# A change to a kernel

A Trainium2 kernel in raw Bass. Each change is traced through the code before it is run; then its result is given, and at the end why.

## The inputs

The reference program's inputs, by name, type and shape:

~~~text
x: float32 [32, 128, 128]
ctx_1024: float32 [32, 120, 128]
fside_BxSxS2_0: float32 [32, 128, 120]
mask_1x1xSxS2_bk0: bool [1, 1, 128, 120]
mask_BxS2_bf0: bool [32, 120]
g_xattn: float32 [2]
g_ffn: float32 [2]
L0_xattn_w_q: float32 [128, 128]
L0_xattn_w_k: float32 [128, 128]
L0_xattn_w_v: float32 [128, 128]
L0_xattn_w_o: float32 [128, 128]
L0_ffn_gate_w: float32 [64, 128]
L0_ffn_gate_b: float32 [64]
L0_ffn_w1: float32 [64, 88, 128]
L0_ffn_w2: float32 [64, 128, 88]
L0_ffn_w3: float32 [64, 88, 128]
L0_ffn_ws1: float32 [176, 128]
L0_ffn_ws2: float32 [128, 176]
L0_ffn_ws3: float32 [176, 128]
L1_xattn_in_proj_weight: float32 [384, 128]
L1_xattn_in_proj_bias: float32 [384]
L1_xattn_out_w: float32 [128, 128]
L1_xattn_out_b: float32 [128]
L1_xattn_head_scales: float32 [16]
L1_ffn_Wr: float32 [128, 8]
L1_ffn_W1: float32 [8, 128, 512]
L1_ffn_b1: float32 [8, 512]
L1_ffn_W2: float32 [8, 512, 128]
L1_ffn_b2: float32 [8, 128]
~~~

## The kernel

This version passes the check below. Parts that the changes do not touch are left out, as marked.

~~~python
from contextlib import ExitStack
import concourse.bass as bass
from concourse import mybir
F32 = mybir.dt.float32
BF16 = mybir.dt.bfloat16
F32R = mybir.dt.float32r
U32 = mybir.dt.uint32
I32 = mybir.dt.int32
U8 = mybir.dt.uint8
ALU = mybir.AluOpType
ACT = mybir.ActivationFunctionType
AX = mybir.AxisListType
B, S, D = 32, 128, 128
KV = 120
H, DK = 16, 8
G = 4
N = B * S
E0, K0, CAP, I0 = 64, 6, 64, 88
SI = 2 * I0
E1, I1 = 8, 512
# ... lines 21 to 30 left out
PAY1 = D + E1
class Steps:
    def __init__(self, eng, sem, per_batch, b, base=0):
        self.eng, self.sem, self.per_batch, self.b, self.k, self.base = eng, sem, per_batch, b, 0, base
    def then(self, instruction, apart=False):
        self.k += 1
        instruction.then_inc(self.sem, 1)
        value = self.b * self.per_batch + self.k + self.base
        if apart:
            Apart.wait(self.eng, self.sem, value)
        else:
            self.eng.wait_ge(self.sem, value)
    def note(self, instruction):
        self.k += 1
        instruction.then_inc(self.sem, 1)
# ... lines 46 to 79 left out
def on(i, offset):
    if isinstance(i, int):
        return i + offset if 0 <= i + offset < B else None
    return i + offset
# ... lines 84 to 102 left out
    return x.rearrange("p (r j d) -> p r j d", r=G, j=G)
def setup_block(nc, t, d, sem, ps):
    loaded, gates = (sem(x) for x in ("weights_loaded", "gates_ready"))
# ... lines 106 to 113 stand in the diff
        (t.gateT, d.gateT),
    ]
    t.later = later = [
        (t.gb, d.gb.partition_broadcast(128)), (t.outb, d.outb.partition_broadcast(128)), (t.wq_in[1], d.wqT1), (t.wk_in[1], d.wkT1), (t.padT_u8, d.padT), (t.pad_u8, d.pad.partition_broadcast(128)),
# ... lines 118 to 123 left out
    with nc.Block() as block:
# ... lines 125 to 134 left out
        def _(pe):
            pe.wait_ge(perm_made, 1)
            nc.tensor.matmul(ps[0][:, 0:2], t.perm[:], t.qkvb[:, 0:2], start=True, stop=True).then_inc(permuted, 1)
        @block.gpsimd
        def _(pool):
            c = Steps(pool, consts, 0, 0)
            select = lambda out, op, fill, base, pattern, cm: c.then(nc.gpsimd.affine_select(
                out=out, in_=out, compare_op=op, fill=fill, base=base, pattern=pattern, channel_multiplier=cm))
            for tile in (t.ident, t.identb):
                c.then(nc.gpsimd.memset(tile[:], 0.0))
# ... lines 145 to 152 stand in the diff
            t.consts_made = c.k
            t.value_bias_made, t.out_bias_made = 5, 11
# ... lines 155 to 161 stand in the diff
                tile, src = tokens(q)
                act.dma_start(tile, src).then_inc(t.tokens_loaded, 16)
        @block.vector
        def _(dve):
            c = Chain(dve)
            c.then(nc.vector.memset(t.Vb[:], 0.0))
            c.then(nc.vector.memset(with_ones(t.Vb[:])[:, :, DK:DK + 1], 1.0))
            dve.wait_ge(loaded, n_first)
# ... lines 170 to 176 stand in the diff
            nc.vector.tensor_copy(grouped(t.perm[:]), by_group(t.ident[:])).then_inc(perm_made, 1)
            dve.wait_ge(permuted, 1)
            c.then(nc.vector.tensor_copy(t.qkb[:], ps[0][:, 0:2]))
            c.then(nc.vector.tensor_scalar(t.qbs[:], t.qkb[:, 0:1], -DK ** -0.5, None, ALU.mult))
            dve.wait_ge(gates, 1)
            c.end()
def attention_block(nc, L, t, d, sem_, ps):
    def sem(name):
        return sem_(f"{name}_{L}")
    ev = Named()
    ev.ctx_loaded = t.ctx_loaded if L == 0 else sem("ctx_loaded")
    ev.rows_stored = sem("rows_stored")
    ev.stats1 = sem("stats1")
    ev.xn = sem("xn")
    ev.xT = sem("xT")
    ev.xTc = sem("xTc")
    ev.qkv = sem("qkv")
    ev.q_kept = sem("q_kept")
    ev.k_heads = sem("k_heads")
    ev.k_kept = sem("k_kept")
    ev.v_kept = sem("v_kept")
    ev.scores = sem("scores")
    ev.mins = sem("mins")
    ev.exped = sem("exped")
    ev.turned = sem("turned")
    ev.pt_dve = sem("pt_dve")
    ev.pt_act = sem("pt_act")
    ev.pv = sem("pv")
    ev.out = sem("out")
    ev.proj = sem("proj")
    ev.resid = sem("resid")
    ev.stats2 = sem("stats2")
    ev.xn2 = sem("xn2")
# ... lines 210 to 215 stand in the diff
    ev.v0, ev.v1, ev.v4, ev.p1, ev.p2 = t.chains
    base = (lambda per_batch0: 0) if L == 0 else (lambda per_batch0: B * per_batch0)
    if L == 0:
        ev.shares = sem("shares")
        ev.v5 = sem("choice_chain")
        ev.xkept = sem("xkept")
        ev.sel = sem("sel")
        ev.sel_kept = sem("sel_kept")
        ev.cleared = sem("choices_cleared")
    else:
        ev.rstd1 = sem("rstd1")
        ev.bias_loaded = sem("bias_loaded")
        ev.bias_parts = sem("bias_parts")
        ev.p0 = sem("p0")
        ev.p3 = sem("p3")
        ev.y_loaded = sem("expert_rows_loaded")
        ev.ysum = sem("ysum")
        ev.y_used = sem("y_used")
        ev.outb = sem("outb")
        ev.sums_cleared = sem("sums_cleared")
    wq, wk, wv, wo = t.wqT[L], t.wkT[L], t.wvT[L], t.woT[L]
    sc_w = E0 if L == 0 else E1
    M, PV, TB, SC = ps[0], ps[1], ps[2:4], ps[4:8]
    xT_ps, xT2_ps = M[:, 0:S], M[:, S:2 * S]
    q_ps, k_ps, v_ps = M[:, 0:S], M[:, S:S + KV], M[0:KV, S + KV:S + KV + D]
    lg_ps = M[:, S + KV + D:S + KV + D + sc_w]
# ... lines 242 to 245 left out
    def used(eng, event, value):
        if not isinstance(value, int) or value > 0:
            eng.wait_ge(event, value)
    def heads(bank):
        return bank[:, 0:G * KV].rearrange("p (j k) -> p j k", j=G)
    with nc.Block() as block:
        @block.sync
        def _(sp):
# ... lines 254 to 263 left out
            def clear_sums(b):
                sp.dma_start(row(d.sums, b).rearrange("p (x c) -> p x c", x=2),
                             t.zeros[:, 0:4 * D].unsqueeze(1).broadcast_to([S, 2, 4 * D])).then_inc(ev.sums_cleared, 16)
# ... lines 267 to 270 left out
            def store_rows(b, v):
                Apart.wait(sp, ev.payload, b + 1)
                if L == 0:
                    Apart.wait(sp, ev.shares, b + 1)
                    used(sp, ev.rows_stored, 16 * b)
                    sp.dma_start(row(d.rows0, b), t.payload[:, v, 0:PAY0]).then_inc(ev.rows_stored, 16)
                else:
                    used(sp, ev.rows_stored, 16 * b)
                    sp.dma_start(row(d.rows, b), t.payload[:, v, 0:PAY1]).then_inc(ev.rows_stored, 16)
# ... lines 280 to 306 left out
        def _(pe):
            def transpose_x(b, u):
                pe.wait_ge(ev.xn, b + 1)
                nc.tensor.transpose(xT_ps, t.xn[:, u, :], t.ident[:]).then_inc(ev.xT, 1)
            def transpose_x2(b, v):
                pe.wait_ge(ev.xn2, b + 1)
                nc.tensor.transpose(xT2_ps, t.payload[:, v, 0:D], t.ident[:]).then_inc(ev.xT2, 1)
            def project(b, u):
                pe.wait_ge(ev.xTc, b + 1)
                pe.wait_ge(ev.ctx_loaded, 16 * (b + 1))
                nc.tensor.matmul(q_ps, wq[:], t.xnT[:, u, :], start=True, stop=True)
                nc.tensor.matmul(k_ps, wk[:], t.ctx[:, u, :], start=True, stop=True)
                nc.tensor.matmul(v_ps, t.ctx[:, u, :], wv[:], start=True, stop=True).then_inc(ev.qkv, 1)
            def logits(b, u):
                router = t.gateT if L == 0 else t.wrT
                nc.tensor.matmul(lg_ps, t.xT2[:, u, :], router[:], start=True, stop=True).then_inc(ev.logits, 1)
# ... lines 323 to 330 left out
            def scores(b, u):
                Apart.wait(pe, ev.q_kept, b + 1)
                Apart.wait(pe, ev.k_heads, b + 1)
                for r in range(G):
                    rows = slice(32 * r, 32 * r + 32)
                    nc.tensor.matmul(heads(SC[r]), t.qf[rows, u, :], t.Km[rows, u, :, :],
# ... lines 337 to 365 stand in the diff
                for j in range(G):
                    mm = nc.tensor.matmul(pv_ps[32 * j:32 * j + 32, S * (r // 2):S * (r // 2) + S],
# ... lines 368 to 371 left out
            def project_out(b, u):
                pe.wait_ge(ev.out, b + 1)
                if L == 0 and isinstance(b, int) and b == BIAS_AT:
# ... lines 375 to 391 stand in the diff
                    values(before, (k + 3) % 4, 2)
                if here is not None:
                    turn(here, 0)
                if after is not None:
# ... lines 396 to 412 stand in the diff
                    biases(after, w, 2)
                if before is not None:
                    project_out(before, w)
                if after is not None:
                    biases(after, w, 3)
                    scores(after, w)
            pipelined(pe, step)
        @block.scalar
# ... lines 421 to 428 stand in the diff
                nc.scalar.activation(t.Kf[:, u, :], k_ps, ACT.Identity, bias=kb).then_inc(ev.k_kept, 1)
                nc.scalar.activation(t.qf[:, u, :], q_ps, ACT.Identity, bias=qb,
                                     scale=-DK ** -0.5).then_inc(ev.q_kept, 1)
                used(act, ev.pv, G * (b - 3))
# ... lines 433 to 440 stand in the diff
                for j in range(G):
                    e = nc.scalar.activation(t.P[:, r, j, :], heads(SC[r])[:, j, :], ACT.Exp,
                                             bias=t.mx[:, G * r + j:G * r + j + 1], scale=-1.0)
                e.then_inc(ev.exped, 1)
            def keep_turned(b, r):
                if L == 0:
                    act.wait_ge(ev.turned, G * b + r + 1)
                    used(act, ev.pv, G * (b - 1) + r + 1)
                    nc.scalar.activation(t.PT[0:KV, r, :], TB[r % 2][0:KV, :], ACT.Copy).then_inc(ev.pt_act, 1)
                else:
                    Apart.wait(act, ev.turned, G * b + r + 1)
                    Apart.wait(act, ev.pv, G * (b - 1) + r + 1)
                    nc.scalar.activation(t.PT[0:KV, r, :], TB[r % 2][0:KV, :], ACT.Copy,
                                         scale=at_col(t.kept, b)).then_inc(ev.pt_act, 1)
            def copy_x(b, u):
                act.wait_ge(ev.xT, b + 1)
                used(act, ev.qkv, b - 1)
                nc.scalar.activation(t.xnT[:, u, :], xT_ps, ACT.Copy).then_inc(ev.xTc, 1)
            def copy_x2(b, u):
                used(act, ev.logits, b - 1)
# ... lines 461 to 495 stand in the diff
            def rstd(b, u, k, stats, stepsem, v=None):
                Apart.wait(pool, stats, b + 1)
                queries0 = L == 0 and k == 0
                c = Steps(pool, stepsem, 4 if queries0 else 1 if k == 0 else 3, b, base(4 if k == 0 else 3))
                c.then(nc.gpsimd.tensor_scalar(t.rs[:, k, u, :], t.mv[:, k, u, 1:2], EPS, None, ALU.add))
# ... lines 501 to 516 left out
                nc.gpsimd.tensor_tensor(normed, normed, t.rstd[:, k, u, :].broadcast_to([128, D]), ALU.mult).then_inc(made, 1)
# ... lines 518 to 528 left out
            def head_keys(n, w):
                pool.wait_ge(ev.k_kept, n + 1)
                used(pool, ev.scores, G * (n - 1))
                nc.gpsimd.tensor_tensor(t.Km[:, w, :, :], t.Kf[:, w, :].unsqueeze(1).broadcast_to([D, G, KV]),
                                        t.kmask[:].unsqueeze(2).broadcast_to([D, G, KV]),
                                        ALU.mult).then_inc(ev.k_heads, 1)
            def expert_sum(m, u):
# ... lines 536 to 540 left out
                c.then(nc.gpsimd.tensor_tensor(t.ysum[:, u, :], t.yrows[:, u, 0:D], t.yrows[:, u, D:2 * D], ALU.add))
                nc.gpsimd.tensor_tensor(t.ysum[:, u, :], t.ysum[:, u, :], t.yrows[:, u, 2 * D:3 * D],
                                        ALU.add).then_inc(ev.ysum, 1)
                c.end()
            def add_out_bias(n):
                Apart.wait(pool, ev.xn, n + 1)
# ... lines 547 to 554 stand in the diff
                Apart.wait(pool, ev.xT2c, p + 1)
                nc.gpsimd.tensor_copy(at(t.XT, p), t.xT2[:, u, :]).then_inc(ev.xkept, 1)
            const = Steps(pool, t.constants, 0, 0)
            const.k = t.consts_made
            def select(out, op, fill, offset, pattern, cm):
                const.then(nc.gpsimd.affine_select(out=out, in_=out, compare_op=op, fill=fill, base=offset,
                                                   pattern=pattern, channel_multiplier=cm))
# ... lines 562 to 671 left out
        def _(dve):
            ve = nc.vector
            def first_stats(b, k, event, c):
                used(dve, event, b)
                if k == 1 or L == 0:
                    used(dve, ev.xn if k == 0 else ev.xn2, b - 1)
                c.note(ve.bn_stats(t.st[:, k, :], at(t.X, b)))
            def last_stats(u, k, event, c):
                c.settle(apart=True)
                ve.bn_aggr(t.mv[:, k, u, :], t.st[:, k, :]).then_inc(event, 1)
            def stats(b, u, k, event, c):
                first_stats(b, k, event, c)
                last_stats(u, k, event, c)
            def add_experts(m, u):
                Apart.wait(dve, ev.ysum, m + 1)
                ve.scalar_tensor_tensor(at(t.X, m), t.ysum[:, u, :], ffn_gate, at(t.X, m), ALU.mult,
                                        ALU.add).then_inc(ev.y_used, 1)
            def experts_added(m):
                Apart.wait(dve, ev.y_used, m + 1)
            def norm1(n, u, c):
# ... lines 692 to 694 left out
                ve.tensor_scalar(t.xn[:, u, :], at(t.X, n), t.mv[:, 0, u, 0:1], t.rstd[:, 0, u, :],
                                 ALU.subtract, ALU.mult).then_inc(ev.xn, 1)
            def head_min(i, r):
                dve.wait_ge(ev.scores, G * i + r + 1)
                ve.tensor_reduce(t.mx[:, G * r:G * r + G], heads(SC[r]), AX.X, ALU.min).then_inc(ev.mins, 1)
            def keep_turned(i, r):
                dve.wait_ge(ev.turned, G * i + r + 1)
                used(dve, ev.pv, G * (i - 1) + r + 1)
                if L == 0:
                    ve.tensor_copy(t.PT[0:KV, r, :], TB[r % 2][0:KV, :]).then_inc(ev.pt_dve, 1)
                else:
                    ve.tensor_scalar(t.PT[0:KV, r, :], TB[r % 2][0:KV, :], at_col(t.kept, i), None,
                                     ALU.mult).then_inc(ev.pt_dve, 1)
# ... lines 708 to 724 left out
            def residual(p, u):
                dve.wait_ge(ev.proj, p + 1)
                if L == 1:
                    dve.wait_ge(ev.outb, p + 1)
                elif isinstance(p, int) and p == BIAS_AT:
                    dve.wait_ge(t.constants, t.consts_made + t.out_bias_made)
# ... lines 731 to 750 stand in the diff
            def fence0(c):
                c.settle(apart=True)
                c.note(ve.memset(t.top8[:, K0:8], BIG))
            def mark0(p, c):
                c.settle(apart=True)
                c.note(ve.match_replace(t.marked[:], t.top8[:], t.biased[:], BIG))
            def choose0(p, u, c):
                c.settle()
                used(dve, ev.sel_kept, p - 1)
                ve.tensor_tensor(t.sel[:, u, :], t.marked[:], t.biased[:], ALU.not_equal).then_inc(ev.sel, 1)
            def number0(p, u, v, c):
# ... lines 762 to 770 stand in the diff
                u, w = k % 2, (k + 1) % 2
                here, before, routed, chosen = on(i, 0), on(i, -1), on(i, -4), None if draining(i) else on(i, -5)
                s0 = None if on(i, 3) is None else Steps(dve, ev.v0, 1, on(i, 3), base(1))
                s1 = None if before is None else Steps(dve, ev.v1, 4, before, base(4))
                s4 = None if routed is None else Steps(dve, ev.v4, 2, routed, base(2))
                s5 = None if chosen is None else Steps(dve, ev.v5, 3, chosen)
                if here is not None:
                    for r in range(G):
                        head_min(here, r)
# ... lines 780 to 786 stand in the diff
                    keep_turned(here, 0)
                if s5 is not None:
                    mark0(chosen, s5)
                if s1 is not None:
                    turn_values(before, s1)
# ... lines 792 to 795 left out
                if s0 is not None:
                    if isinstance(i, int) and i == 1:
                        dve.wait_ge(t.tokens_loaded, 16 * 7)
                    first_stats(on(i, 3), 0, ev.stats1, s0)
                if s1 is not None:
                    divide(s1)
                if s0 is not None:
# ... lines 803 to 822 stand in the diff
                if draining(i, 1) and routed is not None:
                    now = Steps(dve, ev.v5, 3, routed)
                    top0(routed, now)
                    fence0(now)
                    mark0(routed, now)
                    choose0(routed, u, now)
                    number0(routed, u, k, now)
                    now.end()
            def step(i, k):
# ... lines 832 to 835 left out
                here, before = on(i, 0), on(i, -1)
                held = isinstance(i, int) and i == -1
                s0 = None if on(i, 3) is None or held else Steps(dve, ev.v0, 1, on(i, 3), base(1))
                s1 = None if before is None else Steps(dve, ev.v1, 4, before, base(4))
                s4 = None if on(i, -4) is None else Steps(dve, ev.v4, 2, on(i, -4), base(2))
                if here is not None:
# ... lines 842 to 848 stand in the diff
                    keep_turned(here, 0)
                if s1 is not None:
                    turn_values(before, s1)
                if isinstance(i, int) and i == 0:
                    first = Steps(dve, ev.v0, 1, 2, base(1))
# ... lines 854 to 864 left out
                if s0 is not None:
                    experts_added(on(i, 3))
                    first_stats(on(i, 3), 0, ev.stats1, s0)
                if s1 is not None:
                    divide(s1)
                if s0 is not None:
# ... lines 871 to 888 stand in the diff
            pipelined(dve, step)
def experts0_block(nc, t, d, sem, ps):
# ... lines 891 to 930 left out
    with nc.Block(no_gpsimd_drain=True) as block:
# ... lines 932 to 972 left out
        def _(pe):
# ... lines 974 to 999 left out
            def project(b):
                if b == 0:
                    pe.wait_ge(l_cumb, 3)
                else:
                    pe.wait_ge(s_zadd, b)
                pe.wait_ge(s_u, 2 * b + 2)
                for k in range(T4):
                    for c in range(2):
                        mm = nc.tensor.matmul(Z[:, D * k:D * k + D], t.uT[:, c, S * k:S * k + S],
                                              t.ws2T[:, c, :], start=(c == 0), stop=(c == 1))
                mm.then_inc(s_z, 1)
# ... lines 1011 to 1072 left out
        def _(act):
# ... lines 1074 to 1081 left out
            for g in range(NG):
# ... lines 1083 to 1085 left out
                nc.scalar.activation(t.xpT[:, g % 2, :], TP[:, :], ACT.Copy).then_inc(r_Tc, 1)
# ... lines 1087 to 1094 left out
        def _(dve):
            ve = nc.vector
            c = Chain(dve)
            def gated(b, half):
# ... lines 1099 to 1102 left out
                ve.tensor_tensor(t.uT[:, half, :], pair(n)[1][0:I0, :], t.silu[:, n % 2, :], ALU.mult).then_inc(s_u, 1)
            def add_shared(b):
                dve.wait_ge(s_z, b + 1)
                rows = t.X[:, T4 * b:T4 * b + T4, :].rearrange("p k d -> p (k d)")
                ve.scalar_tensor_tensor(rows, Z[:, :], t.gate[:, 1:2], rows, ALU.mult, ALU.add).then_inc(s_zadd, 1)
# ... lines 1108 to 1112 left out
            def keep_counts(j):
                ve.tensor_tensor(t.cumb[:, 4 * j:4 * j + 4, 0:128], CUM[j][:].rearrange("p (q s) -> p q s", q=4),
                                 t.tile_first[:, 4 * j:4 * j + 4].unsqueeze(2).broadcast_to([128, 4, 128]),
                                 ALU.add).then_inc(l_cumb, 1)
# ... lines 1117 to 1131 left out
            def count(n):
                dve.wait_ge(l_pick, n + 1)
                for h in range(2):
                    bank = PICK[:, 129 * h:129 * h + 129]
                    ve.tensor_scalar(t.place_junk[:, 2 * (n % 3) + h, :], bank[:, 0:128], t.place_rank[:], bank[:, 128:129],
                                     ALU.is_le, ALU.add,
                                     accum_out=t.place_tokf[:, 2 * n + h:2 * n + h + 1]).then_inc(l_counted, 1)
# ... lines 1139 to 1210 left out
def choice_block(nc, t, d, sem, ps):
# ... lines 1212 to 1216 left out
    with nc.Block() as block:
# ... lines 1218 to 1244 left out
        def _(pool):
            c = Steps(pool, p_step, 0, 0)
            for h in range(2):
                c.then(nc.gpsimd.memset(t.to_tiles[:, h, :], 0.0))
                v = t.to_tiles[:, h, :].rearrange("p (g r) -> p g r", g=4)
                c.then(nc.gpsimd.affine_select(out=v, in_=v, compare_op=ALU.not_equal, fill=1.0, base=-64 * h,
                                               pattern=[[-16, 4], [0, 32]], channel_multiplier=1))
        @block.vector
        def _(dve):
# ... lines 1254 to 1270 left out
            def find_bits(k):
# ... lines 1272 to 1280 left out
                s.then(ve.tensor_scalar(t.enough[:], ps[1][:, 0:3], float(K1), 0.0, ALU.is_ge, ALU.add,
                                        accum_out=t.pair[:]))
# ... lines 1283 to 1298 left out
            for h in range(2):
                thr = t.thr[:, h:h + 1].bitcast(F32)
                c.note(ve.tensor_scalar(t.gt[:, h, :], t.sT[:, h, :], thr, 0.0, ALU.is_gt, ALU.add,
                                        accum_out=t.cnt[:, h:h + 1]))
                c.note(ve.tensor_scalar(t.eq[:, h, :], t.sT[:, h, :], thr, 0.0, ALU.is_equal, ALU.add,
                                        accum_out=t.cnt2[:, h:h + 1]))
# ... lines 1305 to 1327 left out
def experts1_block(nc, t, d, sem, ps):
# ... lines 1329 to 1333 left out
    ev = Named()
    ev.oh = sem("moe_oh")
    ev.counted = sem("moe_counted")
    ev.picked = sem("moe_picked")
    ev.listed = sem("moe_listed")
    ev.placing = sem("moe_placing")
    ev.gathered = [sem(f"moe_gathered{u}") for u in range(2)]
    ev.placed = [sem(f"moe_placed{u}") for u in range(2)]
    ev.turned = sem("moe_turned")
    ev.turned_copied = sem("moe_turned_copied")
    ev.hidden = sem("moe_hidden")
    ev.gelu = sem("moe_gelu")
    ev.out = sem("moe_out")
    ev.scaled = sem("moe_scaled")
    ev.weights = sem("moe_weights")
    ev.sums = [sem(f"moe_sums_loaded{q}") for q in range(PARTS)]
    ev.summed = sem("moe_summed")
    ev.stored = sem("moe_stored")
    ev.v_y = sem("moe_v_y")
    ev.gate_ready = sem("moe_gate_ready")
# ... lines 1354 to 1361 left out
    with nc.Block() as block:
# ... lines 1363 to 1449 left out
        def _(act):
# ... lines 1451 to 1456 left out
            def gelu(e, s):
                for c in range(C1):
                    act.wait_ge(ev.hidden, 8 * e + 4 * s + c + 1)
                    later(act, ev.out, 2 * e + s - 1)
                    nc.scalar.activation(t.ge[:, s, c, :], HB[c][:, :], ACT.Gelu,
                                         bias=t.b1x[:, e % 2, c:c + 1]).then_inc(ev.gelu, 1)
# ... lines 1463 to 1495 left out
        def _(dve):
# ... lines 1497 to 1505 left out
            def ranges(e, half):
# ... lines 1507 to 1509 left out
                ve.scalar_tensor_tensor(t.oh[:, part], t.slotno[:, part], t.lasts[:, e:e + 1], t.oh[:, part], ALU.is_lt,
                                        ALU.mult).then_inc(ev.oh, 1)
            def count(e, half):
                for k in range(HALF * half, HALF * half + HALF):
                    dve.wait_ge(ev.picked, NT * e + k + 1)
                    ve.tensor_scalar(t.junk2[:, k % 2, :], TB[k % 2][:, 0:128], t.rank[:, k:k + 1],
                                     TB[k % 2][:, 128:129], ALU.is_le, ALU.add,
                                     accum_out=t.tokf[:, e % 2, k:k + 1]).then_inc(ev.counted, 1)
            def keep_list(e, half):
# ... lines 1519 to 1521 left out
                ve.tensor_scalar(t.sum_rows[:, e, part], t.tokf[:, e % 2, part], float(E1), float(e), ALU.mult,
                                 ALU.add).then_inc(ev.placing, 1)
            def gates(e):
                dve.wait_ge(ev.gathered[e % 2], gathers(e))
                ve.tensor_scalar(t.gs[:, e % 2, :], t.xg[:, e % 2, :, D + e:D + e + 1].rearrange("p k o -> p (k o)"),
                                 t.gate[:, 3:4], None, ALU.mult).then_inc(ev.gate_ready, 1)
                dve.wait_ge(ev.gate_ready, e + 1)
            def scale(e, s):
# ... lines 1530 to 1537 left out
                ve.tensor_tensor(y, y, t.gs[:, e % 2, 4 * s:4 * s + 4].unsqueeze(2).broadcast_to([128, 4, D]),
                                 ALU.mult).then_inc(ev.scaled, 1)
            def add_sums(e):
                for q in range(PARTS):
# ... lines 1542 to 1544 left out
                    ve.tensor_tensor(t.X[:, part, :], t.X[:, part, :], columns(e)[:, part, :], ALU.add).then_inc(ev.summed, 1)
# ... lines 1546 to 1568 left out
def flamingo_kernel(nc, **dram):
# ... lines 1570 to 1589 left out
    d.gb = dram["gb"]
# ... lines 1591 to 1608 left out
    with ExitStack() as ctx:
        def sem(name):
            return ctx.enter_context(nc.semaphore(name))
# ... lines 1612 to 1615 left out
        def tile(where, name, shape, dt, partitions=128):
            return where.enter_context(nc.sbuf_tensor(name, [partitions] + shape, dt))
        t.X = tile(ctx, "X", [B, D], F32)
# ... lines 1619 to 1628 left out
        t.slotno = tile(ctx, "slotno", [K1], F32)
        t.same = tile(ctx, "same", [128], F32)
        t.same_b = tile(ctx, "same_b", [128], BF16)
        t.earlier = tile(ctx, "earlier", [128], F32)
        ps = [ctx.enter_context(nc.psum_tensor(f"bank{k}", [128, 512], F32)) for k in range(8)]
        with ExitStack() as ex0:
# ... lines 1635 to 1649 left out
            t.gb = tile(ex0, "gb", [E0], F32)
# ... lines 1651 to 1671 left out
            t.kmask4 = tile(ex0, "kmask4", [G, G], F32)
# ... lines 1673 to 1678 left out
            t.on = tile(ex0, "on", [S], F32)
# ... lines 1680 to 1685 left out
            t.rstd = tile(ex0, "rstd", [2, 2, 1], F32)
            t.mx = tile(ex0, "mx", [H], F32)
            t.rsum = tile(ex0, "rsum", [16], F32)
# ... lines 1689 to 1698 stand in the diff
            t.sel = tile(ex0, "sel", [2, E0], F32)
            t.ysum = tile(ex0, "ysum", [2, D], F32)
            t.wqT = [tile(ex0, f"wqT{L}", [D], F32) for L in range(2)]
# ... lines 1702 to 1716 left out
                t.iota_s = tile(exs, "iota_s", [K1], I32)
# ... lines 1718 to 1829 left out
~~~

## The check

Each version is built for the chip and then run in the instruction-level simulator with its race detector on. The run must end, and the outputs must be finite and agree with the reference within bounds. A version can fail by a data race, a semaphore race, a deadlock, NaN or inf, wrong values, a read of memory that it has not written, or a refusal by the build. The simulator fills memory that was never written with NaN and refuses most reads of bytes that still belong to an earlier tile.

## Change 1, to the kernel above

~~~diff
--- before.py
+++ after.py
@@ -106,8 +106,8 @@
     t.ctx_loaded = sem("ctx_loaded_0")
     consts = t.constants = sem("constants_step")
     t.tokens_loaded, t.rest_loaded = sem("tokens_loaded"), sem("rest_loaded")
-    numbered, slots_made = sem("slots_numbered"), sem("slot_numbers_made")
-    consts_made, perm_made, permuted = (sem(x) for x in ("key_masks_made", "order_made", "biases_ordered"))
+    numbered = sem("slots_numbered")
+    perm_made, permuted = (sem(x) for x in ("order_made", "biases_ordered"))
     first = [
         (t.graw, d.graw.partition_broadcast(128)), (t.mask_u8, d.mask0),
         (t.wq_in[0], d.wqT0), (t.wk_in[0], d.wkT0), (t.qkvb, d.qkvb), (t.wvT[0], d.wvT0), (t.woT[0], d.woT0),
@@ -145,8 +145,8 @@
                 select(tile[:], ALU.not_equal, 1.0, 0, [[-1, 128]], 1)
             c.then(nc.gpsimd.memset(t.kmask4[:], 1.0))
             select(t.kmask4[:], ALU.is_ge, 0.0, 0, [[-DK, G], [-32, G]], 1)
-            nc.gpsimd.affine_select(out=t.kmask4[:], in_=t.kmask4[:], compare_op=ALU.is_ge, fill=0.0, base=DK - 1,
-                                    pattern=[[DK, G], [32, G]], channel_multiplier=-1).then_inc(consts_made, 1)
+            select(t.kmask4[:], ALU.is_ge, 0.0, DK - 1, [[DK, G], [32, G]], -1)
+            t.key_masks_made = c.k
             c.then(nc.gpsimd.memset(t.minus_half[:], -0.5))
             nc.gpsimd.iota(t.iota_s[:], pattern=[[1, K1]], base=0, channel_multiplier=0).then_inc(numbered, 1)
             c.then(nc.gpsimd.memset(t.zeros[:], 0.0))
@@ -155,7 +155,7 @@
         @block.scalar
         def _(act):
             act.wait_ge(numbered, 1)
-            nc.scalar.activation(t.slotno[:], t.iota_s[:], ACT.Copy).then_inc(slots_made, 1)
+            nc.scalar.activation(t.slotno[:], t.iota_s[:], ACT.Copy)
             act.wait_ge(loaded, n_first)
             nc.scalar.activation(t.gate[:], t.graw[:], ACT.Tanh).then_inc(gates, 1)
             for q in range(1, 8):
@@ -170,7 +170,7 @@
             c.then(nc.vector.tensor_scalar(t.mask0[:], t.mask_u8[:], NEG, -NEG, ALU.mult, ALU.add))
             c.then(nc.vector.tensor_copy(t.mask_f[:], t.mask_u8[:]))
             c.then(nc.vector.tensor_reduce(t.rowany[:], t.mask_f[:], AX.X, ALU.max))
-            dve.wait_ge(consts_made, 1)
+            dve.wait_ge(consts, t.key_masks_made)
             c.then(nc.vector.tensor_reduce(t.kmask[:], t.kmask4[:], AX.X, ALU.add))
             c.then(nc.vector.tensor_copy(grouped(t.wqT[0][:]), by_group(t.wq_in[0][:])))
             c.then(nc.vector.tensor_copy(grouped(t.wkT[0][:]), by_group(t.wk_in[0][:])))
@@ -210,6 +210,7 @@
     ev.xT2 = sem("xT2")
     ev.xT2c = sem("xT2c")
     ev.logits = sem("logits")
+    ev.logits_kept = sem("logits_kept")
     ev.negmax = sem("negmax")
     ev.rexp = sem("rexp")
     ev.payload = sem("payload")
@@ -337,29 +338,22 @@
                                      start=False, stop=True).then_inc(ev.scores, 1)
             def turn(b, r):
                 pe.wait_ge(ev.exped, G * b + r + 1)
-                if L == 1:
-                    if r == 0:
-                        used(pe, ev.pt_act, b)
-                    elif r == 2:
-                        pe.wait_ge(ev.pt_dve, 3 * b + 1)
-                    else:
-                        used(pe, ev.pt_dve, 3 * (b - 1) + (3 if r == 1 else 5))
-                elif r < 2:
-                    used(pe, ev.pt_act, 2 * (b - 1) + r + 1)
+                if r == 0:
+                    used(pe, ev.pt_act, 2 * b)
+                elif r == 1:
+                    used(pe, ev.pt_dve, 2 * b)
+                elif r == 2:
+                    pe.wait_ge(ev.pt_dve, 2 * b + 1)
                 else:
-                    pe.wait_ge(ev.pt_dve, 2 * b + r - 1)
+                    pe.wait_ge(ev.pt_act, 2 * b + 1)
                 for j in range(G):
                     mm = nc.tensor.transpose(TB[r % 2][0:KV, S * j:S * j + S], t.P[:, r, j, :], t.ident[:])
                 mm.then_inc(ev.turned, 1)
             def values(b, v, r):
-                if L == 1 and r == 2:
-                    pe.wait_ge(ev.pt_act, b + 1)
-                elif L == 1:
-                    pe.wait_ge(ev.pt_dve, 3 * b + min(r, 2) + 1)
-                elif r < 2:
-                    pe.wait_ge(ev.pt_dve, 2 * b + r + 1)
+                if r in (0, 3):
+                    pe.wait_ge(ev.pt_dve, 2 * b + 1 + r // 3)
                 else:
-                    pe.wait_ge(ev.pt_act, 2 * b + r - 1)
+                    pe.wait_ge(ev.pt_act, 2 * b + r)
                 if r == 0:
                     used(pe, ev.resid, b)
                     Apart.wait(pe, ev.v_kept, b + 1)
@@ -375,17 +369,32 @@
                     pe.wait_ge(t.constants, t.consts_made + t.value_bias_made)
                     nc.tensor.matmul(bias_ps, t.wq_in[1][:], t.woT[1][:], start=True, stop=True)
                 nc.tensor.matmul(o_ps, t.oT[:, u, :], wo[:], start=True, stop=True).then_inc(ev.proj, 1)
+            def small_transposes(i, k):
+                u, w = k % 2, (k + 1) % 2
+                if on(i, 1) is not None:
+                    pe.wait_ge(ev.v_kept, on(i, 1) + 1)
+                if on(i, -4) is not None:
+                    pe.wait_ge(ev.logits_kept, on(i, -4) + 1)
+                if on(i, 2) is not None:
+                    transpose_x(on(i, 2), u)
+                if on(i, -3) is not None:
+                    transpose_x2(on(i, -3), (k + 1) % 4)
+            def small_products(i, k):
+                u, w = k % 2, (k + 1) % 2
+                if on(i, -3) is not None:
+                    pe.wait_ge(ev.xT2c, on(i, -3) + 1)
+                if on(i, 2) is not None:
+                    project(on(i, 2), u)
+                if on(i, -3) is not None:
+                    logits(on(i, -3), w)
             def step(i, k):
                 u, w = k % 2, (k + 1) % 2
                 here, before, after = on(i, 0), on(i, -1), on(i, 1)
+                starting = L == 1 and isinstance(i, int) and i <= 1
                 if before is not None:
                     turn(before, 3)
-                if on(i, -4) is not None:
-                    pe.wait_ge(ev.xT2c, on(i, -4) + 1)
-                if after is not None:
-                    project(after, w)
-                if on(i, -4) is not None:
-                    logits(on(i, -4), u)
+                if not starting:
+                    small_transposes(i, k)
                 if before is not None:
                     values(before, (k + 3) % 4, 0)
                     values(before, (k + 3) % 4, 1)
@@ -396,17 +405,13 @@
                     biases(after, w, 0)
                 if before is not None:
                     values(before, (k + 3) % 4, 3)
+                if starting:
+                    small_transposes(i, k)
                 if here is not None:
                     turn(here, 1)
                 if after is not None:
                     biases(after, w, 1)
-                    used(pe, ev.v_kept, after + 1)
-                if on(i, -4) is not None:
-                    pe.wait_ge(ev.rexp, on(i, -4) + 1)
-                if on(i, 2) is not None:
-                    transpose_x(on(i, 2), u)
-                if on(i, -3) is not None:
-                    transpose_x2(on(i, -3), (k + 1) % 4)
+                small_products(i, k)
                 if here is not None:
                     turn(here, 2)
                 if after is not None:
@@ -421,8 +426,6 @@
         def _(act):
             def keep_projections(b, u, v):
                 act.wait_ge(ev.qkv, b + 1)
-                if on_logits(b) is not None:
-                    act.wait_ge(ev.negmax, on_logits(b) + 1)
                 used(act, ev.k_heads, b - 1)
                 used(act, ev.scores, G * (b - 1))
                 qb, kb = (0.0, 0.0) if L == 0 else (t.qbs[:], t.qkb[:, 1:2])
@@ -433,8 +436,6 @@
                 nc.scalar.activation(
                     t.Vb[0:KV, v, :, :].rearrange("p g (r x) -> p g r x", x=48)[:, :, :, 0:DK],
                     v_ps.rearrange("p (g r d) -> p g r d", g=2 * G, r=2), ACT.Copy).then_inc(ev.v_kept, 1)
-            def on_logits(b):
-                return b - 5 if not isinstance(b, int) or b >= 5 else None
             def exponentials(b, r):
                 act.wait_ge(ev.mins, G * b + r + 1)
                 used(act, ev.turned, G * (b - 1) + r + 1)
@@ -461,35 +462,43 @@
                 if L == 0:
                     used(act, ev.xkept, b - 1)
                 nc.scalar.activation(t.xT2[:, u, :], xT2_ps, ACT.Copy).then_inc(ev.xT2c, 1)
-            def router_exp(b, u):
+            def keep_logits(b, v):
+                act.wait_ge(ev.logits, b + 1)
+                used(act, ev.rexp, b - 3)
+                used(act, ev.negmax, b - 3)
+                nc.scalar.activation(t.lg[:, v, 0:sc_w], lg_ps, ACT.Copy).then_inc(ev.logits_kept, 1)
+            def router_exp(b, v):
                 act.wait_ge(ev.negmax, b + 1)
-                used(act, ev.payload, b - 1)
+                used(act, ev.payload, b - 3)
                 if L == 0:
-                    used(act, ev.shares, b - 1)
-                nc.scalar.activation(t.ex[:, u, 0:sc_w], lg_ps, ACT.Exp, bias=t.negmax[:, u, :],
-                                     accum_out=t.exsum[:, u, :]).then_inc(ev.rexp, 1)
+                    used(act, ev.shares, b - 3)
+                nc.scalar.activation(t.ex[:, v, 0:sc_w], t.lg[:, v, 0:sc_w], ACT.Exp, bias=t.negmax[:, v, :],
+                                     accum_out=t.exsum[:, v, :]).then_inc(ev.rexp, 1)
             def step(i, k):
                 u, w = k % 2, (k + 1) % 2
                 here = on(i, 0)
-                if L == 0 and on(i, -1) is not None:
-                    keep_turned(on(i, -1), 3)
                 if here is not None:
                     exponentials(here, 0)
                     exponentials(here, 1)
-                if on(i, 1) is not None:
-                    keep_projections(on(i, 1), w, (k + 1) % 4)
-                if on(i, -4) is not None:
-                    router_exp(on(i, -4), u)
-                if here is not None:
-                    exponentials(here, 2)
-                    exponentials(here, 3)
-                    keep_turned(here, 2)
                 if on(i, -3) is not None:
                     act.wait_ge(ev.xT2, on(i, -3) + 1)
                 if on(i, 2) is not None:
                     copy_x(on(i, 2), u)
                 if on(i, -3) is not None:
                     copy_x2(on(i, -3), w)
+                if here is not None:
+                    exponentials(here, 2)
+                    exponentials(here, 3)
+                if on(i, -4) is not None:
+                    router_exp(on(i, -4), k)
+                if here is not None:
+                    keep_turned(here, 1)
+                if on(i, -3) is not None:
+                    keep_logits(on(i, -3), (k + 1) % 4)
+                if on(i, 2) is not None:
+                    keep_projections(on(i, 2), u, (k + 2) % 4)
+                if here is not None:
+                    keep_turned(here, 2)
             pipelined(act, step)
         @block.gpsimd
         def _(pool):
@@ -547,8 +556,8 @@
                 nc.gpsimd.tensor_tensor(at(t.X, n), at(t.X, n), t.outbg[:], ALU.add).then_inc(ev.outb, 1)
             def keep_choice(p, u, v):
                 pool.wait_ge(ev.sel, p + 1)
-                nc.gpsimd.tensor_tensor(t.payload[:, v, D:D + E0], t.ex[:, u, :],
-                                        t.exrec[:, u, :].broadcast_to([128, E0]), ALU.mult).then_inc(ev.shares, 1)
+                nc.gpsimd.tensor_tensor(t.payload[:, v, D:D + E0], t.ex[:, v, :],
+                                        t.exrec[:, v, :].broadcast_to([128, E0]), ALU.mult).then_inc(ev.shares, 1)
                 dst = t.selall[:, :, p:p + 1] if isinstance(p, int) else t.selall[:, :, bass.ds(p, 1)]
                 nc.gpsimd.tensor_copy(dst.rearrange("p e o -> p (e o)"), t.sel[:, u, :]).then_inc(ev.sel_kept, 1)
             def keep_xT(p, u):
@@ -731,20 +740,21 @@
                     ve.scalar_tensor_tensor(t.outbg[:], bias_ps, t.gate[:, 2:3], t.outbg[:], ALU.mult, ALU.add)
                 ve.scalar_tensor_tensor(at(t.X, p), o_ps, attn_gate, at(t.X, p), ALU.mult,
                                         ALU.add).then_inc(ev.resid, 1)
-            def stats2(p, u, c):
+            def first_stats2(p, c):
                 Apart.wait(dve, ev.resid, p + 1)
-                stats(p, u, 1, ev.stats2, c)
-            def router_max(p, u):
-                dve.wait_ge(ev.logits, p + 1)
-                ve.tensor_reduce(t.negmax[:, u, :], lg_ps, AX.X, ALU.max, negate=True).then_inc(ev.negmax, 1)
-            def router_invert(p, u, c):
+                first_stats(p, 1, ev.stats2, c)
+            def router_max(p, v):
+                dve.wait_ge(ev.logits_kept, p + 1)
+                used(dve, ev.rexp, p - 3)
+                ve.tensor_reduce(t.negmax[:, v, :], t.lg[:, v, 0:sc_w], AX.X, ALU.max, negate=True).then_inc(ev.negmax, 1)
+            def router_invert(p, v, c):
                 dve.wait_ge(ev.rexp, p + 1)
                 if L == 0:
-                    used(dve, ev.shares, p - 1)
-                c.note(ve.reciprocal(t.exrec[:, u, :], t.exsum[:, u, :]))
-            def biased0(p, u, v, c):
+                    used(dve, ev.shares, p - 3)
+                c.note(ve.reciprocal(t.exrec[:, v, :], t.exsum[:, v, :]))
+            def biased0(p, v, c):
                 c.settle()
-                c.note(ve.scalar_tensor_tensor(t.biased[:], t.ex[:, u, :], t.exrec[:, u, :], t.gb[:], ALU.mult, ALU.add))
+                c.note(ve.scalar_tensor_tensor(t.biased[:], t.ex[:, v, :], t.exrec[:, v, :], t.gb[:], ALU.mult, ALU.add))
             def top0(p, c):
                 Apart.wait(dve, ev.v4, 2 * p + 2)
                 c.note(ve.max(t.top8[:], t.biased[:]))
@@ -762,9 +772,9 @@
                 dve.wait_ge(ev.sel, p + 1)
                 ve.tensor_tensor_scan(t.payload[:, v, D + E0:PAY0], t.sel[:, u, :], t.sel[:, u, :], 0.0, ALU.add,
                                       ALU.max).then_inc(ev.payload, 1)
-            def router1(p, u, v, c):
+            def router1(p, v, c):
                 c.settle()
-                c.then(ve.tensor_scalar(t.payload[:, v, D:PAY1], t.ex[:, u, 0:E1], t.exrec[:, u, :], None, ALU.mult))
+                c.then(ve.tensor_scalar(t.payload[:, v, D:PAY1], t.ex[:, v, 0:E1], t.exrec[:, v, :], None, ALU.mult))
                 dst = t.scores1[:, :, p:p + 1] if isinstance(p, int) else t.scores1[:, :, bass.ds(p, 1)]
                 ve.tensor_copy(dst.rearrange("p e o -> p (e o)"), t.payload[:, v, D:PAY1]).then_inc(ev.payload, 1)
             def first_step(i, k):
@@ -780,7 +790,9 @@
                 if s5 is not None:
                     top0(chosen, s5)
                 if s4 is not None:
-                    router_max(routed, u)
+                    router_max(routed, k)
+                if before is not None:
+                    keep_turned(before, 3)
                 if s5 is not None:
                     fence0(s5)
                 if here is not None:
@@ -803,20 +815,19 @@
                     last_stats(w, 0, ev.stats1, s0)
                 if s1 is not None:
                     turn_back(before, w, s1)
-                if here is not None:
-                    keep_turned(here, 1)
                 if s5 is not None:
                     number0(chosen, w, (k + 3) % 4, s5)
-                if s4 is not None:
-                    router_invert(routed, u, s4)
                 if s1 is not None:
                     residual(before, w)
+                    first_stats2(before, s1)
+                if s4 is not None:
+                    router_invert(routed, k, s4)
+                if s1 is not None:
+                    last_stats(w, 1, ev.stats2, s1)
                 if s4 is not None:
                     if isinstance(i, int) and i == 4:
                         dve.wait_ge(t.rest_loaded, t.rest_count)
-                    biased0(routed, u, k, s4)
-                if s1 is not None:
-                    stats2(before, w, s1)
+                    biased0(routed, k, s4)
                 for c in (s0, s1, s4, s5):
                     if c is not None:
                         c.end()
@@ -842,7 +853,7 @@
                     for r in range(G):
                         head_min(here, r)
                 if s4 is not None:
-                    router_max(on(i, -4), u)
+                    router_max(on(i, -4), k)
                 if before is not None:
                     keep_turned(before, 3)
                 if here is not None:
@@ -871,18 +882,17 @@
                     last_stats(w, 0, ev.stats1, s0)
                 if s1 is not None:
                     turn_back(before, w, s1)
-                if here is not None:
-                    keep_turned(here, 1)
-                if s4 is not None:
-                    router_invert(on(i, -4), u, s4)
                 if s1 is not None:
                     residual(before, w)
+                    first_stats2(before, s1)
+                if s4 is not None:
+                    router_invert(on(i, -4), k, s4)
                 if s1 is not None:
-                    stats2(before, w, s1)
+                    last_stats(w, 1, ev.stats2, s1)
                 if s0 is not None and not (isinstance(i, int) and i == 0):
                     norm1(on(i, 3), w, s0)
                 if s4 is not None:
-                    router1(on(i, -4), u, k, s4)
+                    router1(on(i, -4), k, s4)
                 for c in (s0, s1, s4):
                     if c is not None:
                         c.end()
@@ -1689,10 +1699,11 @@
             t.oT = tile(ex0, "oT", [2, S], F32)
             t.payload = tile(ex0, "payload", [4, PAY0], F32)
             t.xT2 = tile(ex0, "xT2", [2, D], F32)
-            t.negmax = tile(ex0, "negmax", [2, 1], F32)
-            t.ex = tile(ex0, "ex", [2, E0], F32)
-            t.exsum = tile(ex0, "exsum", [2, 1], F32)
-            t.exrec = tile(ex0, "exrec", [2, 1], F32)
+            t.negmax = tile(ex0, "negmax", [4, 1], F32)
+            t.lg = tile(ex0, "lg", [4, E0], F32)
+            t.ex = tile(ex0, "ex", [4, E0], F32)
+            t.exsum = tile(ex0, "exsum", [4, 1], F32)
+            t.exrec = tile(ex0, "exrec", [4, 1], F32)
             t.biased = tile(ex0, "biased", [E0], F32)
             t.top8 = tile(ex0, "top8", [8], F32)
             t.marked = tile(ex0, "marked", [E0], F32)
~~~

### Trace

1. Hunks in order.
 - Setup: `slots_made` and `consts_made` go. The last `kmask4` select becomes a step of `consts`, and DVE waits `t.key_masks_made`.
 - New semaphore `logits_kept`.
 - PE `turn`/`values`: one PT split for both layers.
 - PE `project` moves to batch i+2. The transposes move to the front of the step, except L=1 with i<=1.
 - ACT: `keep_projections(i+2)`, new `keep_logits` into `t.lg`, exp read from `t.lg`, four slots, new step order.
 - Pool: `ex`/`exrec` indexed by v.
 - DVE: `router_max` reads `t.lg`. `keep_turned(before,3)` is now in both layers, `keep_turned(here,1)` is gone, and stats2 is split around `router_invert`.
 - Tiles: `negmax`, `ex`, `exsum`, `exrec` get 4 slots, and `lg` is new.

2. Setup counts. Pool steps: ident 1,2; identb 3,4; kmask4 memset 5, selects 6,7. So `key_masks_made` = 7, `minus_half` 8, `zeros` 9, and `t.consts_made` = 9. Later waits are `t.consts_made + ...`, and `const.k = t.consts_made`, so they shift together. Each `then` waits on itself, so value 7 has one meaning. The pool body stands before the vector body, so the attribute exists when DVE is written. The `slotno` copy loses its increment. No printed line waits on `slots_made`, and its consumer is in a later block. Lines 118-134 are left out.

3. Who keeps each PT? DVE keeps r=3 of i-1, then r=0 of i, so `pt_dve` is 2b+1 for r=0 and 2b+2 for r=3. ACT keeps r=1 then r=2, so `pt_act` is 2b+1 and 2b+2. `turn` bank reuse:
 - r=0 writes TB[0], last read by ACT at (b-1, r=2): `pt_act, 2 * b`.
 - r=1 writes TB[1], last read by DVE at (b-1, r=3): `pt_dve, 2 * b`.
 - r=2 follows DVE r=0: `2 * b + 1`.
 - r=3 follows ACT r=1: `pt_act, 2 * b + 1`.

 `values`: r=0 gives 2b+1, r=3 gives 2b+2 on DVE; r=1 gives 2b+1, r=2 gives 2b+2 on ACT. With b=0, r=3 this is pt_dve 2. All match. PT overwrite is guarded by `ev.pv, G * (b - 1) + r + 1` on both engines.

4. Can bank M collide? It holds xT 0:128, xT2 128:256, q 0:128, k 128:248, v 248:376 and lg 376:440. The Trainium skill's PSUM page says two engines on one bank and quadrant collide whatever the columns, so every hand-over matters.
 - Middle step i=10: PE waits `v_kept` 12 and `logits_kept` 7, then transposes x(12) and x2(7). ACT waits xT2 8 before `copy_x(12)`, so PE has finished writing.
 - PE waits xT2c 8 and xTc 13, then writes q, k, v(12) and lg(7).
 - ACT waits logits 8 in `keep_logits` before its first read, then reads q, k, v. PE's next write waits v_kept 13 and logits_kept 8.
 - DVE no longer reads M: `router_max` takes `t.lg`.

5. Ends of M's use. i=-2: no v_kept wait, `transpose_x(0)`, `project(0)`. i=-1: v_kept 1, closing it. i=3: first logits(0). i=4: waits logits_kept 1. i=30: v_kept 32, x2(27). i=31: logits_kept 28 alone, and step 29 was the last projection. i=34: x2(31) after logits_kept 31. Each hand-over is ordered.

6. Slots of the projections. Batch i+2 has parity u, and `project`, `copy_x` and `keep_projections` all use u. Vb slot (k+2)%4 belongs to i+2, and `values(before, (k+3)%4)` to i-1. Overwriting Vb slot b%4 waits `pv` G*(b-3), which covers values(b-4). Kf waits k_heads b-1, qf waits scores G*(b-1). xnT waits qkv b-1. All cover the batch two earlier.

7. Four-slot router data. Batch i-4 has slot k, i-3 has (k+1)%4, and chosen i-5 has (k+3)%4, matching `number0` and the payload slot.
 - `lg` rewrite for b waits rexp b-3 and negmax b-3, so both readers of b-4 are done.
 - `negmax` rewrite waits rexp p-3.
 - `ex`/`exsum` rewrite waits payload b-3, and shares b-3 in L=0, which covers `biased0`, `router1` and `keep_choice`.
 - `exrec` waits shares p-3 in L=0; its other reader there, `biased0`, is waited by `top0` (`ev.v4, 2 * p + 2`), and L=1's product is waited with `c.then`.
 - First writes: `keep_logits` precedes `router_max`, exp precedes the reciprocal. Nothing unwritten is read.

8. With a runtime i, `used` waits without a zero test, and `router_exp` waits i-7. Does the loop begin low enough to make that negative? The existing `sel_kept` wait is already i-6 and `pipelined` is left out. The printed lines give no failure.

9. Deadlock, step i=10, L=0. ACT exp(10,0),(10,1) needs mins, and DVE head_min needs scores(10) from PE step 9. PE turn(9,3) needs pt_act 19, from ACT step 9. Transposes need v_kept 12 and logits_kept 7, both ACT step 9, with xn(12) and xn2(7). stats1(12) comes from DVE step 9 and stats2(7) from DVE step 8. PE values(9,0..2) use step 9 products. values(9,3) needs pt_dve 20, which DVE keeps after `router_max(6)`; that needs logits_kept 7 and the older rexp 3. turn(10,1) needs the same count. ACT copies let `small_products` run; `keep_turned(10,1)` follows exp 2,3 and router_exp(6), whose negmax is already made. DVE `router_invert(6)` waits rexp 7, reached without residual. project_out(9) needs `turn_back`, which precedes residual. No printed cycle.

10. Could pool normalise x(12) only after something PE step 10 must release? That would close a cycle through `transpose_x` now standing before `values`. Pool's step order is in lines 562-671, left out. Likewise, SP must have loaded ctx(12) one step sooner than before; its order is in lines 280-306, also left out. The printed lines do not decide either.

11. L=1 start. At i=0, PE issues turn(0,0) and only then the transposes. DVE's norm of batch 2 follows `keep_turned(here,0)`. ACT waits in `copy_x(2)` after exponentials 0 and 1, enough for turn(0,0). At i=1, `values(0,0..3)` precede the transposes, so DVE's `turn_values` is released before xn(3) is needed. `starting` covers exactly these held norms. From i=2, norm1(i+2) stands at the end of the previous DVE step.

12. DVE stats split: `first_stats2` notes one s1 step, `last_stats` settles s1; `router_invert` notes only s4. Counts stay 4 and 2, and `biased0` settles s4. `lg` adds 1024 bytes, `ex` 512, the rest 24: small. The operands of `keep_logits`, `router_max` and `router_exp` are fp32 SBUF, or PSUM read by ACT, which is legal.

13. Weighing: no printed fault. The riskiest new access is PE's early transposes into bank M, closed by `pe.wait_ge(ev.v_kept, on(i, 1) + 1)` with the `logits_kept` wait. The remaining doubt is a hang through the hidden pool or SP order. The forecast is a pass.

Verdict before the run: it passes the check (chance of passing: 73 in 100).

### Result

The version passed the check. It also gave the right result on a Trainium2 chip.

## Why change 1 passed

A near version failed with a data race:

~~~text
PsumBankConflict: PSUM bank conflict (core 0): Activation READ(bank0) and the earlier PE WRITE(bank0) both use PSUM bank 0, partitions 0-31, and nothing orders them: the earlier instruction is PE instruction #167 and engine Activation is only synchronized with PE instructions through #166.
Prior Instruction I-698 :  PE Matmult out=[dt.float32@bank0_set+376:[[512, 128], [1, 64]]] in=[dt.float32@gateT_set:[[64, 128], [1, 64]], dt.float32@xT2_set:[[256, 128], [1, 128]]] start_tensor_calc=True stop_tensor_calc=True tile_size=(128, 128) tile_position=(0, 0)  update:S[logits_0]++1
[cut]
~~~

From that version to this one (the hunks that bear on the fault; 8 others are left out):

~~~diff
--- before.py
+++ after.py
@@ -211,4 +211,5 @@
     ev.xT2c = sem("xT2c")
     ev.logits = sem("logits")
+    ev.logits_kept = sem("logits_kept")
     ev.negmax = sem("negmax")
     ev.rexp = sem("rexp")
@@ -373,4 +374,6 @@
                 if on(i, 1) is not None:
                     pe.wait_ge(ev.v_kept, on(i, 1) + 1)
+                if on(i, -4) is not None:
+                    pe.wait_ge(ev.logits_kept, on(i, -4) + 1)
                 if on(i, 2) is not None:
                     transpose_x(on(i, 2), u)
@@ -384,6 +387,4 @@
                     project(on(i, 2), u)
                 if on(i, -3) is not None:
-                    if on(i, -4) is not None:
-                        pe.wait_ge(ev.rexp, on(i, -4) + 1)
                     logits(on(i, -3), w)
             def step(i, k):
@@ -462,4 +463,9 @@
                     used(act, ev.xkept, b - 1)
                 nc.scalar.activation(t.xT2[:, u, :], xT2_ps, ACT.Copy).then_inc(ev.xT2c, 1)
+            def keep_logits(b, v):
+                act.wait_ge(ev.logits, b + 1)
+                used(act, ev.rexp, b - 3)
+                used(act, ev.negmax, b - 3)
+                nc.scalar.activation(t.lg[:, v, 0:sc_w], lg_ps, ACT.Copy).then_inc(ev.logits_kept, 1)
             def router_exp(b, v):
                 act.wait_ge(ev.negmax, b + 1)
@@ -467,5 +473,5 @@
                 if L == 0:
                     used(act, ev.shares, b - 3)
-                nc.scalar.activation(t.ex[:, v, 0:sc_w], lg_ps, ACT.Exp, bias=t.negmax[:, v, :],
+                nc.scalar.activation(t.ex[:, v, 0:sc_w], t.lg[:, v, 0:sc_w], ACT.Exp, bias=t.negmax[:, v, :],
                                      accum_out=t.exsum[:, v, :]).then_inc(ev.rexp, 1)
             def step(i, k):
@@ -484,11 +490,14 @@
                     exponentials(here, 2)
                     exponentials(here, 3)
+                if on(i, -4) is not None:
+                    router_exp(on(i, -4), k)
+                if here is not None:
                     keep_turned(here, 1)
+                if on(i, -3) is not None:
+                    keep_logits(on(i, -3), (k + 1) % 4)
                 if on(i, 2) is not None:
                     keep_projections(on(i, 2), u, (k + 2) % 4)
                 if here is not None:
                     keep_turned(here, 2)
-                if on(i, -3) is not None:
-                    router_exp(on(i, -3), (k + 1) % 4)
             pipelined(act, step)
         @block.gpsimd
@@ -732,11 +741,11 @@
                 ve.scalar_tensor_tensor(at(t.X, p), o_ps, attn_gate, at(t.X, p), ALU.mult,
                                         ALU.add).then_inc(ev.resid, 1)
-            def stats2(p, u, c):
+            def first_stats2(p, c):
                 Apart.wait(dve, ev.resid, p + 1)
-                stats(p, u, 1, ev.stats2, c)
+                first_stats(p, 1, ev.stats2, c)
             def router_max(p, v):
-                dve.wait_ge(ev.logits, p + 1)
+                dve.wait_ge(ev.logits_kept, p + 1)
                 used(dve, ev.rexp, p - 3)
-                ve.tensor_reduce(t.negmax[:, v, :], lg_ps, AX.X, ALU.max, negate=True).then_inc(ev.negmax, 1)
+                ve.tensor_reduce(t.negmax[:, v, :], t.lg[:, v, 0:sc_w], AX.X, ALU.max, negate=True).then_inc(ev.negmax, 1)
             def router_invert(p, v, c):
                 dve.wait_ge(ev.rexp, p + 1)
@@ -1690,4 +1701,5 @@
             t.xT2 = tile(ex0, "xT2", [2, D], F32)
             t.negmax = tile(ex0, "negmax", [4, 1], F32)
+            t.lg = tile(ex0, "lg", [4, E0], F32)
             t.ex = tile(ex0, "ex", [4, E0], F32)
             t.exsum = tile(ex0, "exsum", [4, 1], F32)
~~~

The easiest place to break is the hand-over of bank 0 after `small_products`. On PE, `project(on(i, 2), u)` ends with the matmul that increments `ev.qkv`. `logits(on(i, -3), w)` then writes `lg_ps` in the same bank. Of the step's PE writes to bank 0, `keep_projections` waits only for those up to `ev.qkv`, so by itself it leaves ACT's reads of `k_ps`, `q_ps` and `v_ps` unordered against the logits write.

The near version had exactly this order: no ACT wait on `ev.logits` stood before `keep_projections`, and `router_exp` came last. Its message names the matmul at `bank0_set+376` with `S[logits_0]++1` as #167, with ACT synchronized only through #166. The reader is likely a projection copy and #166 likely the `v_ps` matmul; the printed part names neither.

Here `keep_logits(on(i, -3), (k + 1) % 4)` precedes `keep_projections`, and its first line is `act.wait_ge(ev.logits, b + 1)`. All of PE's bank 0 writes of the step are then complete before ACT reads the products. The router's maximum and exponential read `t.lg` in SBUF. PE waits for `ev.v_kept` and `ev.logits_kept` before its next transposes.

The message gives the rule of unordered use of one bank. The PSUM page of the Trainium skill gives it per bank and quadrant, even for different columns, and says the hardware raises an error rather than stalling.

The trace in hindsight. The forecast was right. Step 4 decided it: "ACT waits logits 8 in `keep_logits` before its first read, then reads q, k, v" is the order that the near version lacked. Step 13 ranks the early transposes as riskiest, but the near run broke at the ACT read after the products.

Step 9 is false in "whose negmax is already made": `router_max(6)` is issued after `head_min(10, 3)`, so the `ev.mins` waits do not prove it; `act.wait_ge(ev.negmax, b + 1)` does. Step 11 is false in "covers exactly these held norms": `i <= 1` also covers i=-2 and -1.

"DVE no longer reads M" in step 4 rests on left-out definitions of `o_ps` and `bias_ps`. Steps 8 and 10 left open `pipelined` and the Pool and SP order; the pass settles these for this run.

To carry over. When several matmuls write different columns of one PSUM bank and quadrant and signal different semaphores, check that each reader's engine has waited for the last write issued there that does not itself wait for the read, not only for the columns it reads. Recheck this whenever reads or products are reordered.
